# A change to a kernel

A Trainium2 kernel in raw Bass. Each change is traced through the code before it is run; then its result is given, and at the end why.

## The inputs

From the reference program:

~~~python
kernel_name = 'mk_gnn_ffn_d4_gnn_r16_f70b1a'
~~~

The reference program's inputs, by name, type and shape:

~~~text
x: float32 [3125, 256]
src: int32 [103125]
dst: int32 [103125]
edge_attr_64: float32 [103125, 64]
edge_type_8: int32 [103125]
edge_weight: float32 [103125]
node_type_4: int32 [3125]
L0_gnn_w: float32 [256, 256]
L0_gnn_b: float32 [256]
L0_ffn_sW1: float32 [256, 256]
L0_ffn_sb1: float32 [256]
L0_ffn_sW2: float32 [256, 128]
L0_ffn_sb2: float32 [128]
L0_ffn_sW3: float32 [128, 256]
L0_ffn_sb3: float32 [256]
L0_ffn_eW1: float32 [4, 256, 128]
L0_ffn_eb1: float32 [4, 128]
L0_ffn_eW2: float32 [4, 128, 64]
L0_ffn_eb2: float32 [4, 64]
L0_ffn_eW3: float32 [4, 64, 256]
L0_ffn_eb3: float32 [4, 256]
L0_ffn_gW: float32 [256, 4]
L0_ffn_gb: float32 [4]
L1_gnn_k_linears: float32 [4, 256, 256]
L1_gnn_q_linears: float32 [4, 256, 256]
L1_gnn_v_linears: float32 [4, 256, 256]
L1_gnn_a_linears: float32 [4, 256, 256]
L1_gnn_relation_att: float32 [8, 4, 64, 64]
L1_gnn_relation_msg: float32 [8, 4, 64, 64]
L1_gnn_relation_pri: float32 [8, 4]
L1_gnn_skip: float32 [4]
L1_ffn_gamma: float32 [256]
L1_ffn_beta: float32 [256]
L1_ffn_Wr: float32 [256, 8]
L1_ffn_br: float32 [8]
L1_ffn_W1: float32 [8, 256, 512]
L1_ffn_b1: float32 [8, 512]
L1_ffn_W2: float32 [8, 512, 256]
L1_ffn_b2: float32 [8, 256]
L2_gnn_Wq: float32 [256, 256]
L2_gnn_Wk: float32 [256, 256]
L2_gnn_Wv: float32 [256, 256]
L2_gnn_W1: float32 [64, 256]
L2_gnn_b1: float32 [256]
L2_gnn_W2: float32 [256, 8]
L2_gnn_b2: float32 [8]
L2_gnn_Wo: float32 [256, 256]
L2_gnn_bo: float32 [256]
L2_ffn_Wr: float32 [256, 8]
L2_ffn_br: float32 [8]
L2_ffn_ln_g: float32 [8, 256]
L2_ffn_ln_b: float32 [8, 256]
L2_ffn_W1: float32 [8, 256, 1024]
L2_ffn_b1: float32 [8, 1024]
L2_ffn_W2: float32 [8, 1024, 256]
L2_ffn_b2: float32 [8, 256]
L3_gnn_W: float32 [256, 256]
L3_gnn_a_src: float32 [256]
L3_gnn_a_dst: float32 [256]
L3_gnn_bias: float32 [256]
L3_ffn_Wr: float32 [256, 8]
L3_ffn_br: float32 [8]
L3_ffn_W1: float32 [8, 256, 256]
L3_ffn_b1: float32 [8, 256]
L3_ffn_g1: float32 [8, 256]
L3_ffn_be1: float32 [8, 256]
L3_ffn_m1: float32 [8, 256]
L3_ffn_v1: float32 [8, 256]
L3_ffn_W2: float32 [8, 256, 256]
L3_ffn_b2: float32 [8, 256]
L3_ffn_g2: float32 [8, 256]
L3_ffn_be2: float32 [8, 256]
L3_ffn_m2: float32 [8, 256]
L3_ffn_v2: float32 [8, 256]
L3_ffn_Wo: float32 [8, 256, 256]
L3_ffn_bo: float32 [8, 256]
~~~

## The kernel

This version passes the check below. Parts that the changes do not touch are left out, as marked.

~~~python
from contextlib import ExitStack
import numpy as np
import concourse.bass as bass
from concourse import mybir
F32 = mybir.dt.float32
BF16 = mybir.dt.bfloat16
I32 = mybir.dt.int32
ACT = mybir.ActivationFunctionType
ALU = mybir.AluOpType
AX = mybir.AxisListType
P = 128
NODES, EDGES, D = 3125, 103125, 256
# ... lines 13 to 16 left out
CHUNKS = -(-EDGES // P)
EPAD = CHUNKS * P
# ... lines 19 to 40 left out
EDGE_ROWS = -(-CHUNKS // P)
# ... lines 42 to 62 left out
    def sb(self, name, shape, dt=F32):
        return self.stack.enter_context(self.nc.sbuf_tensor(self._name(name), shape, dt))
    def ps(self, name, shape, dt=F32):
        return self.stack.enter_context(self.nc.psum_tensor(self._name(name), shape, dt))
    def sem(self, name):
        s = self.nc.alloc_semaphore(self._name(name))
        self.sems.append(s)
        return s
class Chain:
    def __init__(self, eng, sem):
        self.eng, self.sem, self.n, self.base = eng, sem, 0, 0
# ... lines 74 to 77 left out
def setup(k):
    nc = k.nc
    k.x = nc.alloc_sbuf_tensor("x_res", [P, TILES, D], F32)
    k.ident = nc.alloc_sbuf_tensor("ident", [P, P], F32)
# ... lines 82 to 97 left out
        k.weight = lanes.sb("edge_w", [P, CHUNKS])
# ... lines 99 to 101 left out
def edge_records(k, records):
    nc, a = k.nc, k.a
    R = EDGE_ROWS
    spans = [(r, r * P, min(P, CHUNKS - r * P)) for r in range(R)]
    with k.phase() as ph:
# ... lines 107 to 110 left out
        turned = [ph.ps(f"turned{r}", [P, 512]) for r in range(R)]
        type_in, loaded, made, typed = (ph.sem(n) for n in ("type_in", "loaded", "made", "typed"))
        full, filled, stored, padded = (ph.sem(n) for n in ("full", "filled", "stored", "padded"))
        with nc.Block() as block:
            @block.sync
            def _(sp):
                sp.dma_start(etype[:, :], a["etype_lanes"]).then_inc(type_in, 16)
                for n, row in enumerate((a["src_row"], a["dst_rows"].rearrange("p i -> (p i)").rearrange("(o e) -> o e", o=1))):
                    for r, c, m in spans:
                        sp.dma_start(ends[0:m, r, n, :], row[:, c * P:(c + m) * P].rearrange("o (c e) -> (o c) e", e=P)
                                     ).then_inc(loaded, 16)
                sp.wait_ge(padded, 2)
                sp.dma_start(records[0:1, :], outer[0:1, :]).then_inc(stored, 16)
                sp.dma_start(records[1 + EPAD:1 + EPAD + P, :], outer[:, :]).then_inc(stored, 16)
# ... lines 125 to 128 left out
                sp.wait_ge(stored, 16 * (2 + R))
            @block.gpsimd
            def _(pool):
                pool.memset(outer[:, :], 0).then_inc(padded, 1)
                pool.wait_ge(padded, 1)
                pool.memset(outer[:, 1:2], NO_NODE).then_inc(padded, 1)
                pool.memset(fields[:, :, :, :], 0).then_inc(made, 1)
            @block.vector
            def _(dve):
                dve.wait_ge(type_in, 16)
                dve.tensor_copy(etype_f[:, :], etype[:, :]).then_inc(typed, 1)
                dve.wait_ge(loaded, 32 * R)
                dve.wait_ge(made, 1)
# ... lines 142 to 148 left out
            def _(pe):
                pe.wait_ge(typed, 1)
                for r, c, m in spans:
                    pe.transpose(turned[r][0:m, 0:P], etype_f[:, c:c + m], k.ident[:, :]).then_inc(full, 1)
def align_edges(k):
    nc, a = k.nc, k.a
    Q, T = SLOT_ROWS, TILES
# ... lines 156 to 161 left out
    with k.phase() as ph:
# ... lines 163 to 180 left out
        turned = [ph.ps(f"turned{q}", [P, 512]) for q in range(4)]
        consts, counted, summed, chained = (ph.sem(n) for n in ("consts", "counted", "summed", "chained"))
        placed, gathered, unpacked = ph.sem("placed"), ph.sem("gathered"), ph.sem("unpacked")
        tabled, loaded, rowed = (ph.sem(n) for n in ("tabled", "loaded", "rowed"))
        full, copied = ph.sem("full"), ph.sem("copied")
        with nc.Block() as block:
            @block.gpsimd
            def _(pool):
                pool.memset(ones[:, :], 1.0).then_inc(consts, 1)
                pool.memset(ones_c[:, :], 1.0).then_inc(consts, 1)
                pool.iota(chunk[:, :], [[1, Q]], base=0, channel_multiplier=Q,
                          allow_small_or_imprecise_dtypes=True).then_inc(consts, 1)
                pool.wait_ge(placed, 1)
                for q in range(Q):
                    pool.indirect_dma_start(
                        out=records[:, q, :, :].rearrange("p e f -> p (e f)"), out_offset=None, in_=edge_record,
                        in_offset=bass.IndirectOffsetOnAxis(ap=start_i[:, q:q + 1], axis=0)).then_inc(gathered, 16)
            @block.vector
            def _(dve):
# ... lines 200 to 254 left out
                for n in range(2):
                    for q in range(Q):
                        m = n * Q + q
                        dve.wait_ge(full, m + 1)
                        dve.tensor_copy(indices[:, n, q::Q], turned[m % 4][:, 0:SLOTS // Q]).then_inc(copied, 1)
                dve.wait_ge(copied, 2 * Q)
                dve.tensor_copy(k.slot_index[:, :], indices[:, 1, :])
                B = SLOT_BATCH
# ... lines 263 to 276 left out
            def _(pe):
                pe.wait_ge(counted, 1)
                pe.matmul(total[:, 0:T], ones[:, :], below[:, :], start=True, stop=True).then_inc(summed, 1)
                pe.wait_ge(unpacked, 1)
                for n, rows in enumerate((src, typed)):
                    for q in range(Q):
                        m = n * Q + q
                        if m >= 4:
                            pe.wait_ge(copied, m - 3)
                        pe.transpose(turned[m % 4][:, 0:P], rows[:, q, :], k.ident[:, :]).then_inc(full, 1)
            @block.sync
            def _(sp):
# ... lines 289 to 292 left out
                sp.dma_start(k.slot_tile[0:1, :], tile_dram[:, 0:SLOTS // RUN]).then_inc(loaded, 16)
# ... lines 294 to 306 left out
                sp.wait_ge(loaded, 16)
# ... lines 308 to 314 left out
WINDOWS = -(-(CHUNKS + NODE_GROUPS) // WINDOW_UNITS)
UNITS = WINDOWS * WINDOW_UNITS
# ... lines 317 to 320 left out
BLOCK_SLOTS = (BLOCK_WINDOWS - 1) * WINDOW_UNITS + WINDOW_SLOTS
GROUP_SLOTS = UNITS + BLOCK_SLOTS - CHUNKS + WINDOW_SLOTS
def edge_units(k, ph, lane_b, key_b, unit_w, places, evicts, bases):
    nc, a = k.nc, k.a
    R, N = EDGE_ROWS, UNITS
    Q = 4
    W = -(-N // Q)
    spans = [(r, r * P, min(P, CHUNKS + 1 - r * P)) for r in range(R)]
    parts = [(q, q * W, min(W, N - q * W)) for q in range(Q)]
# ... lines 330 to 336 stand in the diff
        ints, lane, key = inner.sb("ints", [P, R, P], I32), inner.sb("lane", [P, R, P]), inner.sb("key", [P, R, P])
        limit, limit_i = inner.sb("limit", [P, 2, R]), inner.sb("limit_i", [P, 2, R], I32)
        shift = inner.sb("chunk_shift", [P, R])
        chosen = inner.sb("chosen", [P, R, N])
        group, slot = inner.sb("group", [1, 1 + N]), inner.sb("slot", [1, WINDOWS, WINDOW_UNITS])
        base, block = inner.sb("base", [1, padded]), inner.sb("block_base", [1, 1 + BLOCKS])
        offset, carry = inner.sb("offset", [1, BLOCKS, BLOCK_WINDOWS]), inner.sb("carry", [1, BLOCKS, BLOCK_WINDOWS])
        sizes = ((0, NODES_EACH), (1, SLOT_COLS))
        lane_ps = [inner.ps(f"lane{q}", [P, 512]) for q in range(Q)]
        key_ps = [inner.ps(f"key{q}", [P, 512]) for q in range(Q)]
# ... lines 347 to 352 stand in the diff
                rows = (a["src_row"], a["dst_rows"].rearrange("p i -> (p i)").rearrange("(o e) -> o e", o=1))
                sp.wait_ge(made, 3)
                for n, row in enumerate(rows):
                    for r, c, m in spans:
# ... lines 357 to 366 stand in the diff
                        "o (c e) -> (o c) e", e=P)).then_inc(loaded, 16)
            @body.gpsimd
            def _(pool):
                pool.memset(ends[:, R - 1, :, :], NO_NODE).then_inc(made, 1)
                pool.memset(ends[:, 0, 2, :], 0).then_inc(made, 1)
                pool.memset(weight[:, R - 1, :], 0.0).then_inc(made, 1)
                pool.iota(chunk[:, :], [[P, R]], base=0, channel_multiplier=1,
                          allow_small_or_imprecise_dtypes=True).then_inc(made, 1)
                pool.iota(numbers[:, :], [[1, N]], base=0, channel_multiplier=0,
                          allow_small_or_imprecise_dtypes=True).then_inc(made, 1)
            @body.vector
# ... lines 378 to 384 stand in the diff
                step(dve.tensor_copy(dstf[:, :, :], ends[:, :, 1, :]))
                step(dve.tensor_copy(limit[:, 1, :], dstf[:, :, P - 1]))
                step(dve.tensor_scalar(limit[:, :, :], limit[:, :, :], float(NODES - 1), None, ALU.min))
                step(dve.tensor_scalar(limit[:, :, :], limit[:, :, :], float(FIFTH), None, ALU.mult))
                step(dve.tensor_copy(limit_i[:, :, :], limit[:, :, :]))
                step(dve.tensor_scalar(limit_i[:, :, :], limit_i[:, :, :], FIFTH_BITS, None, ALU.logical_shift_right))
                step(dve.tensor_copy(limit[:, :, :], limit_i[:, :, :]))
                step(dve.tensor_tensor(limit[:, :, :], limit[:, :, :], chunk[:, :].unsqueeze(1).to_broadcast([P, 2, R]), ALU.add))
                step(dve.tensor_scalar(limit[:, 1, :], limit[:, 1, :], 1.0, None, ALU.add))
                step(dve.tensor_scalar(shift[:, :], chunk[:, :], float(CHUNKS), 2.0 * N, ALU.is_ge, ALU.mult))
# ... lines 395 to 399 left out
                step(dve.tensor_tensor(key[:, :, :], key[:, :, :], shift[:, :].unsqueeze(2).to_broadcast([P, R, P]), ALU.add))
                dve.sem_inc(valued, 1)
                for r, c, m in spans:
# ... lines 403 to 408 left out
                for q, at, n in parts:
                    dve.scalar_tensor_tensor(key_b[:, at:at + n], numbers[:, at:at + n], -float(PAIR_ROWS),
                                             key_ps[q][:, 0:n], ALU.mult, ALU.add).then_inc(keyed, 1)
# ... lines 412 to 432 left out
                    every = (slice(0, 1),) + (slice(None),) * (len(rows.shape) - 1)
                    step(dve.tensor_scalar(rows[every], rows[every], 0.0, None, ALU.max))
                by_window = "o b j -> o (b j)"
                for n, size in sizes:
                    dve.tensor_scalar(evicts[0:1, :, n, :], offset[0:1, :, :], float(size), None, ALU.mult)
                    dve.tensor_scalar(bases[0:1, :, n], block[0:1, 1:], float((NODES_EACH, 1)[n]), None, ALU.mult)
                    step(dve.tensor_scalar(places[0:1, :, WINDOW_UNITS + n], carry[0:1, :, :].rearrange(by_window)[:, 0:WINDOWS],
                                           float(size), None, ALU.mult))
                dve.wait_ge(weighed, 1)
# ... lines 442 to 449 stand in the diff
                    for values, out in ((lane, lane_ps), (key, key_ps)):
                        for q, at, n in parts:
                            ins = pe.matmul(out[q][:, 0:n], values[0:m, r, :], chosen[0:m, r, at:at + n],
                                            start=r == 0, stop=r == R - 1)
                ins.then_inc(summed, 1)
                for q, at, n in parts:
                    pe.wait_ge(taken, q + 1)
                    for r, c, m in spans:
                        ins = pe.matmul(lane_ps[q][0:1, 0:n], chunk[0:m, r:r + 1], chosen[0:m, r, at:at + n],
                                        start=r == 0, stop=r == R - 1)
                ins.then_inc(counted, 1)
                for q, at, n in parts:
                    pe.wait_ge(keyed, q + 1)
                    for r, c, m in spans:
                        ins = pe.matmul(key_ps[q][:, 0:n], weight[0:m, r, :], chosen[0:m, r, at:at + n],
                                        start=r == 0, stop=r == R - 1)
                ins.then_inc(weighed, 1)
def edge_matrices(k):
    nc = k.nc
    U, C, E, W = WINDOW_UNITS, PAIR_ROWS, NODES_EACH, WINDOW_SLOTS
    k.counts = nc.dram_tensor("edge_counts", [P, TILES, GROUP_SLOTS * E], F32, kind="Internal").ap()
    k.pair_weights = nc.dram_tensor("pair_weights", [C, GROUP_SLOTS, P], F32, kind="Internal").ap()
    with k.phase() as ph:
# ... lines 473 to 485 left out
        made, lanes_hot, keys_hot, lanes_wide, keys_weighed = (
            ph.sem(n) for n in ("made", "lanes_hot", "keys_hot", "lanes_wide", "keys_weighed"))
# ... lines 488 to 490 left out
        with nc.Block() as block:
            @block.gpsimd
            def _(pool):
                pool.memset(none[:, :], 0.0).then_inc(made, 1)
                pool.memset(count_stage[:, :, :, :], 0.0).then_inc(made, 1)
                for w in range(WINDOWS):
                    shape = [P, U, C]
                    pool.wait_ge(keys_hot, w + 1)
                    pool.tensor_tensor(key_w[:, w % 2, :, :], hot_key[:, w % 2, :, :],
                                       unit_w[:, w * U:(w + 1) * U].unsqueeze(2).to_broadcast(shape), ALU.mult
                                       ).then_inc(keys_weighed, 1)
            @block.vector
            def _(dve):
                dve.tensor_copy(iota_b[:, :], k.lane_iota[:, :]).then_inc(made, 1)
                dve.memset(weight_stage[:, :, :], 0.0).then_inc(made, 1)
                for window in (count_ps, weight_ps):
                    dve.memset(window[:, :, :], 0.0).then_inc(made, 1)
                dve.wait_ge(made, 6)
# ... lines 509 to 517 left out
            def _(pe):
# ... lines 519 to 527 left out
                pe.wait_ge(made, 6)
# ... lines 529 to 558 left out
            def _(act):
                regs = [[act.alloc_register(ph._name(f"evict{n}_{j}")) for j in range(BLOCK_WINDOWS)] for n in range(2)]
                def widen(w):
                    act.wait_ge(lanes_hot, w + 1)
                    act.activation(lane_f[:, w % 2, :, :], hot_lane[:, w % 2, :, :], ACT.Copy).then_inc(lanes_wide, 1)
                act.wait_ge(made, 6)
                widen(0)
                for w in range(WINDOWS):
# ... lines 567 to 578 left out
                    act.activation(out, counted.rearrange("p g (e s) -> p s g e", s=TILES), ACT.Copy).then_inc(count_kept, 1)
# ... lines 580 to 585 left out
                    act.activation(weight_stage[0:C, b % 2, bass.ds(at, W * P)],
                                   weight_ps[0:C, :, :].rearrange("p b c -> p (b c)"), ACT.Copy).then_inc(weight_kept, 1)
# ... lines 588 to 619 left out
class EdgeMLP:
    def __init__(self, k, ph):
# ... lines 622 to 634 left out
        self.padded = ph.sem("edge_padded")
    def load_weights(self, sp):
# ... lines 637 to 640 left out
        sp.wait_ge(self.padded, 2)
# ... lines 642 to 644 left out
    def pad_weights(self, pool):
        pool.memset(self.w2[:, :, :], 0.0).then_inc(self.padded, 1)
        pool.memset(self.b2[:, :], 0.0).then_inc(self.padded, 1)
# ... lines 648 to 683 left out
def edge_tables(k):
    nc, a = k.nc, k.a
    with k.phase() as ph:
        loaded, made, chained = ph.sem("loaded"), ph.sem("made"), ph.sem("chained")
# ... lines 688 to 702 left out
        with nc.Block() as block:
            @block.sync
            def _(sp):
                sp.dma_start(k.dst[:, :], a["dst_lanes"]).then_inc(loaded, 16)
                sp.dma_start(k.weight[:, :], a["weight_lanes"]).then_inc(loaded, 16)
                sp.dma_start(k.src[:, :], a["src_lanes"]).then_inc(loaded, 16)
                sp.dma_start(k.x[:, :, :], a["x_lanes"]).then_inc(x_in, 16)
                sp.wait_ge(x_in, 16)
            @block.gpsimd
            def _(pool):
                pool.memset(k.ident[:, :], 0.0).then_inc(made, 1)
                pool.iota(k.lane_iota[:, :], [[1, P]], base=0, channel_multiplier=0,
                          allow_small_or_imprecise_dtypes=True).then_inc(made, 1)
                pool.iota(k.lane_col[:, :], [[0, 1]], base=0, channel_multiplier=1,
                          allow_small_or_imprecise_dtypes=True).then_inc(made, 1)
                pool.wait_ge(made, 3)
                pool.affine_select(out=k.ident[:, :], in_=k.ident[:, :], compare_op=ALU.not_equal, fill=1.0,
                                   base=0, pattern=[[-1, P]], channel_multiplier=1).then_inc(made, 1)
                pool.memset(zeros[:, :], 0.0).then_inc(zeroed, 1)
                pool.wait_ge(zeroed, 1)
                pool.dma_start(k.edge_bias[:, EPAD:EPAD + P], zeros[:, :]).then_inc(tail_cleared, 16)
                pool.wait_ge(tail_cleared, 16)
            @block.vector
            def _(dve):
                step = Chain(dve, chained)
                dve.wait_ge(loaded, 48)
                dve.wait_ge(made, 3)
# ... lines 730 to 759 left out
                dve.wait_ge(made, 4)
                dve.tensor_copy(deg[:, :], deg[:, :]).then_inc(made, 1)
                dve.wait_ge(made, 6)
                step(dve.tensor_tensor(k.dinv[:, :], k.dinv[:, :], has[:, :], ALU.mult))
            @block.scalar
            def _(act):
                act.wait_ge(made, 5)
                act.activation(k.dinv[:, :], deg[:, :], ACT.Sqrt).then_inc(made, 1)
# ... lines 768 to 786 left out
def node_tiles(k, ph, src, width, load, rhs, evacuate, store=None, stores=0, xT=None, links=0,
# ... lines 788 to 793 left out
    turned = [ph.ps(f"turned{i}", [P, 512]) for i in range(8 - 3 * banks)]
# ... lines 795 to 801 left out
    with nc.Block() as block:
        @block.sync
        def _(sp):
            weights_count.append(load(sp, weights_in))
            if store:
                with sp.Fori(0, bodies) as i:
                    for u in range(UNROLL):
                        t = i * UNROLL + u
                        sp.wait_ge(product_out, t + 2)
                        store(sp, t, stage[:, u, :], stored[u])
                for u in range(UNROLL):
                    sp.wait_ge(stored[u], 16 * stores * bodies)
# ... lines 814 to 829 left out
            def _(pool):
                with pool.Fori(0, bodies) as i:
                    for u in range(UNROLL):
                        t = i * UNROLL + u
                        pool.wait_ge(ringT_full, t + 1)
                        pool.tensor_copy(xT[:, :, bass.ds(t * P, P)], ringT[:, u, :, :]).then_inc(kept, 1)
        @block.tensor
        def _(pe):
            pe.wait_ge(weights_in, weights_count[0])
            with pe.Fori(0, bodies) as i:
                for u in range(UNROLL):
                    t = i * UNROLL + u
                    pe.wait_ge(ring_full, t + 1)
                    pe.wait_ge(ringT_full, i * UNROLL + max(0, u - len(turned) + 1))
# ... lines 844 to 872 left out
def normal_tiles(k, ph, src, xn, width, load, rhs, evacuate, store=None, stores=0, xT=None, links=0,
# ... lines 874 to 876 left out
    N = 1 if again is None else 2
# ... lines 878 to 883 left out
    turned = [ph.ps(f"turned{i}", [P, 512]) for i in range(8 - 3 * banks)]
# ... lines 885 to 899 left out
    with nc.Block() as block:
        @block.sync
        def _(sp):
            weights_count.append(load(sp, weights_in))
            if affine:
                for n in range(2):
                    sp.dma_start(gb[:, n, :], affine[n].to_broadcast([P, D])).then_inc(affine_in, 16)
            if store:
                for t in range(TILES):
                    sp.wait_ge(product_out, t + 1)
                    store(sp, t, stage[:, t % U, :], stored[t % U])
                for u in range(U):
                    sp.wait_ge(stored[u], 16 * stores * G)
# ... lines 913 to 961 left out
            def _(pool):
                pool.wait_ge(affine_in, 32)
                for g in range(G):
                    pool.wait_ge(normal[1], (g + 1) * U)
                    pool.tensor_tensor(xn[:, span(g), :], xn[:, span(g), :],
                                       gb[:, 0, :].unsqueeze(1).to_broadcast([P, U, D]), ALU.mult).then_inc(gained, 1)
        @block.tensor
        def _(pe):
            pe.wait_ge(weights_in, weights_count[0])
            for g in range(G):
                for t in tiles_of(g):
# ... lines 973 to 976 left out
                    if t >= len(turned):
                        pe.wait_ge(ringT_full, t - len(turned) + 1)
# ... lines 979 to 1058 left out
    RING, S, E = 6, STEP_NODES, NODES_EACH
# ... lines 1060 to 1102 left out
            def _(pool):
                mlp.pad_weights(pool)
            @block.scalar
            def _(act):
                act.sem_inc(mlp.h_out, HIDDEN_BANKS)
                act.sem_inc(mlp.r_out, 1)
                act.wait_ge(mlp.w_in, 16 * (4 + JOBS))
                for b in range(BATCHES):
                    for col in range(2):
                        for kk in range(KK):
                            mlp.activate(act, b, col, kk)
                    mlp.keep(act, b, b % 2)
# ... lines 1115 to 1177 left out
def gate_weights(k, logits, gates, experts, kind, bias=None, chosen=None):
# ... lines 1179 to 1182 left out
    with k.phase() as ph:
# ... lines 1184 to 1188 left out
        loaded, consts, chained, exps, exp_in = (ph.sem(n) for n in ("loaded", "consts", "chained", "exps", "exp_in"))
        n_exp = {"softmax": 1, "top2": 1, "top2_of_softmax": 2, "top2_renormalized": 1}[kind]
        with nc.Block() as block:
            @block.sync
            def _(sp):
                sp.dma_start(br[:, :], bias.to_broadcast([P, E])).then_inc(loaded, 16)
            @block.gpsimd
            def _(pool):
                pool.memset(low[:, :, :], 1.0).then_inc(consts, 1)
                pool.wait_ge(consts, 1)
                pool.affine_select(out=low[:, :, :], in_=low[:, :, :], compare_op=ALU.is_gt, fill=0.0,
                                   base=0, pattern=[[1, E], [-1, E]], channel_multiplier=0).then_inc(consts, 1)
            @block.scalar
            def _(act):
                for n in range(n_exp):
                    act.wait_ge(exp_in, n + 1)
                    act.activation(work[:, :, :], work[:, :, :], ACT.Exp).then_inc(exps, 1)
            @block.vector
            def _(dve):
# ... lines 1208 to 1218 left out
                dve.wait_ge(loaded, 16)
# ... lines 1220 to 1306 left out
            def _(sp):
                if E > 2:
                    with sp.Fori(1, E // 2) as pair:
                        for s in range(2):
                            e = pair * 2 + s
                            sp.wait_ge(out_full, e * TILES)
                            ahead.load(sp, e, s)
# ... lines 1314 to 1444 left out
            def _(sp):
                sp.dma_start(d.nodes.rearrange("(t p) d -> p t d", p=P), xn[:, :, :]).then_inc(nodes_stored, 16)
                sp.dma_start(d.out_bias[:, :, :], out_bias.rearrange("o (e d) -> o e d", e=E).to_broadcast([P, E, D])
                             ).then_inc(d.second_part_in, 16)
                for e in range(E):
                    sp.dma_start(d.second_part[:, e, :], second_part[e, :, :]).then_inc(d.second_part_in, 16)
                sp.wait_ge(nodes_stored, 16)
# ... lines 1452 to 1543 left out
def expert_blocks(k, d, first_part):
    nc = k.nc
    E, C, H, NB = d.experts, d.chunks, d.hidden, d.blocks
    UNITS = 4
    AHEAD = C + UNITS - 1
    with k.phase() as ph:
# ... lines 1550 to 1554 left out
        t_ps = ph.ps("turned", [P, KK, BLOCK])
# ... lines 1556 to 1560 left out
        turned, xT_full, loading = ph.sem("turned"), ph.sem("xT_full"), ph.sem("loading")
# ... lines 1562 to 1571 left out
        with nc.Block() as block:
            @block.sync
            def _(sp):
                reg = sp.alloc_register(ph._name("expert"))
                def load(s, u, turn, left):
                    sp.wait_ge(unit_out, s * C + (UNITS - 1))
                    sp.sem_inc(loading, 1)
                    e = expert_of(sp, reg, s)
                    sp.dma_start(w1[:, u, :], first_part[bass.ds(e, 1), :, :].rearrange("o p c -> (o p) c")
                                 ).then_inc(w1_in[u], 16)
                blocks(sp, load)
            @block.gpsimd
            def _(pool):
                def gather(s):
                    if s > 1:
                        pool.wait_ge(turned, s - 1)
# ... lines 1588 to 1645 left out
            def _(act):
                act.sem_inc(unit_out, AHEAD)
                def hidden(s, u, turn, left):
                    act.wait_ge(out_full, s * 2 + 2)
                    for c in range(C):
                        act.wait_ge(unit_full, s * C + (c + 1))
                        act.activation(hid[:, u, c, :], units[c % UNITS][:, 0:BLOCK], ACT.Gelu,
                                       bias=w1[:, u, d.bias_at + c:d.bias_at + c + 1]).then_inc(unit_out, 1)
                blocks(act, hidden)
# ... lines 1655 to 1695 left out
            def _(sp):
                load(sp, 0)
            @block.scalar
            def _(act):
                load(act, 1)
            @block.vector
            def _(dve):
                for g in range(GROUPS):
                    dve.wait_ge(got_in[g], 16 * 2)
                    for n in range(2):
                        if n == 1:
                            dve.wait_ge(added, (2 * g + 1) * UNROLL)
                        for t in range(g * UNROLL, (g + 1) * UNROLL):
                            xt = k.x[:, t, :]
                            dve.scalar_tensor_tensor(xt, got[:, n, t, :], d.gates[:, n, t:t + 1], xt, ALU.mult, ALU.add
                                                     ).then_inc(added, 1)
# ... lines 1712 to 1726 left out
def load_small(k, pairs):
    with k.phase() as ph:
        loaded = ph.sem("loaded")
        with k.nc.Block() as block:
            @block.sync
            def _(sp):
                for dst, src in pairs:
                    sp.dma_start(dst, src).then_inc(loaded, 16)
                sp.wait_ge(loaded, 16 * len(pairs))
def attention_pass(k, table, qs, heads, sums, bias=None):
    nc = k.nc
    H, B, HD, NB, U = heads, SLOT_BATCH, D // heads, SLOT_BATCHES, SLOT_UNIT
    W, R, E = H * (HD + 1), B * H, U * P
# ... lines 1740 to 1744 left out
    with k.phase() as ph:
# ... lines 1746 to 1761 left out
        bank = ph.ps("small", [P, 512])
# ... lines 1763 to 1795 left out
        with nc.Block() as block:
# ... lines 1797 to 1925 left out
            def _(pe):
# ... lines 1927 to 1981 left out
                def turn_ends(t):
# ... lines 1983 to 1985 left out
                    pe.transpose(ends_ps[:, R:2 * R], top[:, 0:1], k.ident[0:R, 0:R]).then_inc(ends_full, 1)
# ... lines 1987 to 2060 left out
            def _(dve):
# ... lines 2062 to 2076 left out
                dve.tensor_scalar(minus_ident[:, :], k.ident[:, :], -1.0, None, ALU.mult).then_inc(cleared, 1)
# ... lines 2078 to 2091 left out
                def reduce(t, n, made=GROUPS // 2):
                    b = number(t)
                    dve.wait_ge(q_out, b * GROUPS + (n * (GROUPS // 2) + made + QUERY_BANKS))
# ... lines 2095 to 2219 left out
def normalized_sums(k, sums, heads, out):
    HD = D // heads
# ... lines 2222 to 2225 left out
            def _(dve):
                step = Chain(dve, chained)
                step(dve.tensor_scalar(share[:, :, :], sums[:, :, :, HD], 0.5, None, ALU.max))
                step(dve.reciprocal(share[:, :, :], share[:, :, :]))
                for t in range(TILES):
                    ins = dve.tensor_tensor(out[:, t, :].rearrange("p (h d) -> p h d", h=heads), sums[:, t, :, 0:HD],
                                            share[:, t, :].unsqueeze(2).to_broadcast([P, heads, HD]), ALU.mult)
                step(ins)
class TypedWeights:
    def __init__(self, k, ph):
# ... lines 2236 to 2238 left out
        self.loaded, self.zeroed, self.blocked = ph.sem("typed_loaded"), ph.sem("blocks_zeroed"), ph.sem("blocks_in")
    def clear(self, pool):
        pool.memset(self.blocks[:, :, :, :, :], 0.0).then_inc(self.zeroed, 1)
    def begin(self, sp, a):
        HD = D // L1_HEADS
        sp.dma_start(self.weights[:, :, :, :, :], a["L1_gnn_w"]).then_inc(self.loaded, 16)
        sp.dma_start(self.pri[:, :, :], a["L1_gnn_pri"]).then_inc(self.loaded, 16)
# ... lines 2246 to 2259 left out
def order_types(k, ph, order, ahead, gains, eps=1e-5):
# ... lines 2261 to 2281 left out
        ph.sem(n) for n in ("measured", "spreads", "rooted", "inverse", "scaled", "normal"))
    hot_full, inverse_full, nodes_stored = ph.sem("hot_full"), ph.sem("inverse_full"), ph.sem("nodes_stored")
    HD = D // L1_HEADS
    with nc.Block() as block:
        @block.sync
        def _(sp):
            sp.dma_start(types[:, :], a["type_lanes"]).then_inc(typed, 16)
            sp.dma_start(skip[:, :], a["L1_gnn_skip"].to_broadcast([P, E])).then_inc(skipped, 16)
            ahead.begin(sp, a)
            for g in range(G):
                sp.wait_ge(normal, (g + 1) * U)
                sp.dma_start(order.nodes[g * GROUP:(g + 1) * GROUP, :].rearrange("(t p) d -> p t d", p=P),
                             xn[:, g * U:(g + 1) * U, :]).then_inc(nodes_stored, 16)
            sp.wait_ge(nodes_stored, 16 * G)
# ... lines 2296 to 2335 left out
        def _(dve):
# ... lines 2337 to 2412 left out
            dve.wait_ge(ahead.loaded, 32)
# ... lines 2414 to 2419 left out
def typed_tables(k, ahead, order, qs, table):
    nc = k.nc
    HD = D // L1_HEADS
# ... lines 2423 to 2427 left out
    with k.phase() as ph:
# ... lines 2429 to 2436 left out
        t_ps, q_ps = ph.ps("turned", [P, 2, KK, P]), ph.ps("q", [P, 2, D])
# ... lines 2438 to 2440 left out
        turned, xT_full, q_full, q_out = (ph.sem(n) for n in ("turned", "xT_full", "q_full", "q_out"))
        kv_full, kv_out, r_full = (ph.sem(n) for n in ("kv_full", "kv_out", "r_full"))
        outs, stored = [ph.sem(f"related_out{n}") for n in range(2)], [ph.sem(f"stored{n}") for n in range(2)]
        loaded = [ph.sem(f"queries_in{n}") for n in range(2)]
# ... lines 2445 to 2449 left out
        with nc.Block() as block:
            @block.gpsimd
            def _(pool):
                def gather(p):
                    if p >= RING:
                        pool.wait_ge(turned, p - RING + 1)
# ... lines 2456 to 2484 left out
            def _(sp):
                for n in range(KEPT):
                    sp.wait_ge(kept[n], 32 * len(range(n, COUPLES, KEPT)))
                for g in range(G):
                    if g >= 2:
                        sp.wait_ge(less, 2 * g - 3)
                    sp.dma_start(loads[g % 2], order.queries[g * GROUP:(g + 1) * GROUP, :].rearrange("(t p) d -> p t d", p=P)
                                 ).then_inc(loaded[g % 2], 16)
            @block.scalar
            def _(act):
                def keep_turned(p):
                    act.wait_ge(turned, p + 1)
                    act.activation(xT[:, 2 * p:2 * p + 2, :, :], t_ps[:, :, :, :], ACT.Copy).then_inc(xT_full, 1)
                def keep_kv(u):
                    act.wait_ge(kv_full, u + 1)
                    act.activation(kvT[:, u % 2, :, :, :], kv_ps[u % 2][:, :, :, :], ACT.Copy).then_inc(kv_out, 1)
                def cast(g, m):
                    if m == 0:
                        act.wait_ge(loaded[g % 2], 16 * (g // 2 + 1))
# ... lines 2504 to 2507 left out
                    act.activation(parts(g)[m], value, ACT.Copy).then_inc(part, 1)
# ... lines 2509 to 2511 left out
                for s in range(NU):
# ... lines 2513 to 2516 left out
                    for j in range(0, J, 2):
# ... lines 2518 to 2521 left out
                        act.activation(stage[:, s % 2, :, n, o * P + g * HD:o * P + (g + 1) * HD], r_ps[j % 4][:, :, :],
                                       ACT.Copy).then_inc(outs[0], 1)
# ... lines 2524 to 2531 left out
            def _(dve):
# ... lines 2533 to 2550 left out
                dve.wait_ge(ahead.loaded, 32)
# ... lines 2552 to 2570 left out
            def _(pe):
# ... lines 2572 to 2575 left out
                def turn(p):
# ... lines 2577 to 2582 left out
                    ins.then_inc(turned, 1)
# ... lines 2584 to 2615 left out
                pe.wait_ge(ahead.loaded, 32)
# ... lines 2617 to 2627 left out
def layer1_gnn(k):
    nc, a = k.nc, k.a
    H, HD = L1_HEADS, D // L1_HEADS
# ... lines 2631 to 2658 left out
def layer2_gnn(k):
    nc, a = k.nc, k.a
    H = 8
    HD = D // H
# ... lines 2663 to 2705 left out
SPAN_TILES = 3
SPAN = SPAN_TILES * P
def gat_dense(k, ha, scores):
    nc, a = k.nc, k.a
    spans = [(0, 1)] + [(t, min(SPAN_TILES, TILES - t)) for t in range(1, TILES, SPAN_TILES)]
    RING, OUT_BANKS, AHEAD, STORES = 3, 6, 20, 3
    src_scores, dst_scores = scores[:, 0, :], scores[:, 1, :]
    with k.phase() as ph:
# ... lines 2714 to 2724 left out
        turned_ps, row_ps = ph.ps("turned", [P, 512]), ph.ps("row", [P, 512])
        made, loaded, counts_in = ph.sem("made"), ph.sem("loaded"), [ph.sem(f"counts_in{n}") for n in range(STORES)]
        measured, gauged, widened, limited, chained = (
            ph.sem(n) for n in ("measured", "gauged", "widened", "limited", "chained"))
        maxed, joined, turned, lowered, row_full, row_out = (
            ph.sem(n) for n in ("maxed", "joined", "turned", "lowered", "row_full", "row_out"))
# ... lines 2731 to 2738 left out
        with nc.Block() as block:
            @block.sync
            def _(sp):
                for g, (t, n) in enumerate(spans):
                    if g >= STORES:
                        sp.wait_ge(weighted, number(g - STORES + 1, 0))
                    sp.dma_start(counts[:, g % STORES, :, 0:n * P], k.counts[:, :, t * P:(t + n) * P]).then_inc(counts_in[g % STORES], 16)
                    if g == 0:
                        sp.dma_start(bias[:, :], a["L3_gnn_bias"].to_broadcast([P, D])).then_inc(loaded, 16)
                sp.wait_ge(loaded, 16)
            @block.gpsimd
            def _(pool):
                pool.memset(ones[:, :], 1.0).then_inc(made, 1)
            @block.scalar
            def _(act):
                act.wait_ge(ready, 1)
                for g, (t, n) in enumerate(spans):
                    for r, source in enumerate((row_ps, turned_ps)):
                        act.wait_ge(row_full, 2 * g + r + 1)
                        act.activation(rows[:, g % 2, r, 0:n * P], source[:, 0:n * P], ACT.Copy).then_inc(row_out, 1)
# ... lines 2759 to 2764 left out
            def _(pe):
                def turn(g):
# ... lines 2767 to 2772 left out
                    ins.then_inc(turned, 1)
# ... lines 2774 to 2789 left out
                pe.wait_ge(made, 1)
                pe.wait_ge(measured, 1)
                pe.transpose(row_ps[0:2, 0:P], outer[:, :], k.ident[:, :]).then_inc(gauged, 1)
# ... lines 2793 to 2805 left out
            def _(dve):
# ... lines 2807 to 2829 left out
                def lower(g):
                    t, n = spans[g]
                    dve.wait_ge(turned, g + 1)
# ... lines 2833 to 2895 left out
                dve.wait_ge(loaded, 16)
# ... lines 2897 to 2917 left out
def layer3_gnn(k):
    nc, a = k.nc, k.a
    with k.phase() as ph:
        scores, ha = ph.sb("scores", [P, 2, TILES]), ph.sb("h_one", [P, TILES, D + 1])
        with k.phase() as middle:
# ... lines 2923 to 2925 left out
            with k.phase() as inner:
                ps, folded, copied = inner.ps("folded", [P, 512]), inner.sem("folded"), inner.sem("copied")
                filled = inner.sem("filled")
                with nc.Block() as block:
                    @block.gpsimd
                    def _(pool):
                        pool.memset(ha[:, :, D:D + 1], 1.0).then_inc(filled, 1)
                        pool.wait_ge(filled, 1)
                    @block.tensor
                    def _(pe):
                        for kk in range(KK):
                            for o in range(KK):
                                ins = pe.matmul(ps[:, 2 * kk:2 * kk + 2], wo[:, o, kk * P:(kk + 1) * P], att[:, o, :],
                                                start=o == 0, stop=o == KK - 1)
                        ins.then_inc(folded, 1)
                    @block.vector
                    def _(dve):
                        dve.wait_ge(folded, 1)
                        for kk in range(KK):
                            ins = dve.tensor_copy(wt[:, kk, D:D + 2], ps[:, 2 * kk:2 * kk + 2])
                        ins.then_inc(copied, 1)
                        dve.wait_ge(copied, 1)
# ... lines 2948 to 2969 left out
            def _(sp):
                sp.dma_start(bs[:, :, :], a["L0_ffn_sb"]).then_inc(biases_in, 16)
                sp.dma_start(be[:, :, :], a["L0_ffn_eb"]).then_inc(biases_in, 16)
                shared.begin(sp)
                experts.begin(sp)
# ... lines 2975 to 2996 left out
def layer3_ffn(k):
    nc, a = k.nc, k.a
    E, C = 8, len(EXPERTS3.chunks)
    with k.phase() as ph:
# ... lines 3001 to 3006 left out
            def _(sp):
                for t, n in ((b, "b"), (g, "g"), (be, "be"), (m, "m"), (v, "v")):
                    sp.dma_start(t[:, :, :], a[f"L3_ffn_{n}"]).then_inc(norms_in, 16)
                experts.begin(sp)
        with k.phase() as inner:
            xn = inner.sb("xn", [P, TILES, D])
            routed(k, xn, xT, a["L3_ffn_Wr"], E, logits)
        gate_weights(k, logits, gates, E, "softmax", a["L3_ffn_br"])
        with k.phase() as inner:
            chained, rooted = inner.sem("chained"), inner.sem("rooted")
            with nc.Block() as block:
                @block.vector
                def _(dve):
                    step = Chain(dve, chained)
                    dve.wait_ge(norms_in, 80)
                    dve.tensor_scalar(v[:, :, :], v[:, :, :], 1e-3, None, ALU.add).then_inc(rooted, 1)
                    dve.wait_ge(rooted, 2)
                    step(dve.reciprocal(v[:, :, :], v[:, :, :]))
                    step(dve.tensor_tensor(g[:, :, :], g[:, :, :], v[:, :, :], ALU.mult))
                    step(dve.tensor_tensor(b[:, :, :], b[:, :, :], m[:, :, :], ALU.subtract))
                    step(dve.tensor_tensor(b[:, :, :], b[:, :, :], g[:, :, :], ALU.mult))
                    step(dve.tensor_tensor(b[:, :, :], b[:, :, :], be[:, :, :], ALU.add))
                @block.scalar
                def _(act):
                    act.wait_ge(rooted, 1)
                    act.activation(v[:, :, :], v[:, :, :], ACT.Sqrt).then_inc(rooted, 1)
# ... lines 3033 to 3047 left out
            def _(sp):
                full = NODES // P
                sp.dma_start(out[0:full * P, :].rearrange("(t p) d -> p t d", p=P), k.x[:, 0:full, :]
                             ).then_inc(stored, 16)
                sp.dma_start(out[full * P:NODES, :], k.x[0:NODES - full * P, full, :]).then_inc(stored, 16)
                sp.wait_ge(stored, 32)
def lay_out(i):
    o = {}
    def padded(a, rows, fill=0):
        a = np.asarray(a)
        return np.concatenate([a, np.full((rows - a.shape[0],) + a.shape[1:], fill, a.dtype)])
    def lanes(a, fill=0):
        return np.ascontiguousarray(padded(a, EPAD, fill).reshape(CHUNKS, P).T)
    def halves(w):
        w = np.asarray(w)
        s = w.shape
        w = w.reshape(s[:-2] + (s[-2] // P, P, s[-1]))
        return np.ascontiguousarray(np.swapaxes(w, -3, -2))
    def row(b):
        return np.ascontiguousarray(np.asarray(b).reshape(1, -1))
    o["x_lanes"] = np.ascontiguousarray(padded(i["x"], NPAD).reshape(TILES, P, D).transpose(1, 0, 2))
    o["src_row"] = row(padded(i["src"], EPAD))
# ... lines 3070 to 3076 stand in the diff
        cols = []
        for w in matrices:
            w = np.asarray(w)
            w = w.reshape((-1,) + w.shape[-2:])
            rows = -(-w.shape[1] // P) * P
            w = np.concatenate([w, np.zeros((w.shape[0], rows - w.shape[1], w.shape[2]), w.dtype)], axis=1)
            cols.append(halves(w).reshape(w.shape[0], P, -1))
        return np.ascontiguousarray(np.concatenate(cols, axis=2))
    def columns(*vectors):
# ... lines 3086 to 3099 left out
    o["type_lanes"] = np.ascontiguousarray(padded(i["node_type_4"], NPAD).reshape(TILES, P).T)
# ... lines 3101 to 3106 left out
    o["L1_gnn_skip"] = row(i["L1_gnn_skip"])
    o["dst_rows"] = np.ascontiguousarray(padded(i["dst"], EPAD, NO_NODE).reshape(P, CHUNKS))
    o["attr"] = np.ascontiguousarray(padded(i["edge_attr_64"], EPAD).T)
# ... lines 3110 to 3114 left out
    o["L2_gnn_Wo"], o["L2_gnn_bo"] = halves(i["L2_gnn_Wo"]), row(i["L2_gnn_bo"])
    o["L3_gnn_W"], o["L3_gnn_WT"] = halves(i["L3_gnn_W"]), halves(np.asarray(i["L3_gnn_W"]).T)
    o["L3_gnn_att"] = halves(np.stack([np.asarray(i["L3_gnn_a_src"]), np.asarray(i["L3_gnn_a_dst"])], axis=1))
    o["L3_gnn_bias"] = row(i["L3_gnn_bias"])
    o["L0_ffn_gW"], o["L0_ffn_gb"] = halves(i["L0_ffn_gW"]), row(i["L0_ffn_gb"])
    o["L0_ffn_sW"] = packed(i["L0_ffn_sW1"], i["L0_ffn_sW2"], i["L0_ffn_sW3"])
    o["L0_ffn_eW"] = packed(i["L0_ffn_eW1"], i["L0_ffn_eW2"], i["L0_ffn_eW3"])
    o["L0_ffn_sb"], o["L0_ffn_sb3"] = columns(i["L0_ffn_sb1"], i["L0_ffn_sb2"]), row(i["L0_ffn_sb3"])
    o["L0_ffn_eb"], o["L0_ffn_eb3"] = columns(i["L0_ffn_eb1"], i["L0_ffn_eb2"]), row(i["L0_ffn_eb3"])
    o["L1_ffn_gamma"], o["L1_ffn_beta"] = row(i["L1_ffn_gamma"]), row(i["L1_ffn_beta"])
    o["L1_ffn_Wr"], o["L1_ffn_br"] = halves(i["L1_ffn_Wr"]), row(i["L1_ffn_br"])
# ... lines 3126 to 3132 left out
    o["L1_ffn_second"], o["L1_ffn_b2"] = packed(i["L1_ffn_W2"]), row(i["L1_ffn_b2"])
    o["L2_ffn_Wr"], o["L2_ffn_br"] = halves(i["L2_ffn_Wr"]), row(i["L2_ffn_br"])
    o["L2_ffn_first"] = first_parts(i["L2_ffn_W1"], i["L2_ffn_b1"], i["L2_ffn_ln_g"], i["L2_ffn_ln_b"])
    o["L2_ffn_second"], o["L2_ffn_b2"] = packed(i["L2_ffn_W2"]), row(i["L2_ffn_b2"])
# ... lines 3137 to 3153 left out
~~~

## The check

Each version is built for the chip and then run in the instruction-level simulator with its race detector on. The run must end, and the outputs must be finite and agree with the reference within bounds. A version can fail by a data race, a semaphore race, a deadlock, NaN or inf, wrong values, a read of memory that it has not written, or a refusal by the build. The simulator fills memory that was never written with NaN and refuses most reads of bytes that still belong to an earlier tile.

## Change 1, to the kernel above

~~~diff
--- before.py
+++ after.py
@@ -330,7 +330,7 @@
     padded = BLOCKS * BLOCK_WINDOWS
     with k.phase() as inner:
         ends = inner.sb("ends", [P, R, 3, P], I32)
-        weight = inner.sb("weight", [P, R, P])
+        weight, by_lane = inner.sb("weight", [P, R, P]), inner.sb("weight_by_lane", [P, CHUNKS])
         chunk = inner.sb("chunk", [P, R])
         numbers = inner.sb("unit_numbers", [P, N])
         srcf, dstf, tilef = (inner.sb(n, [P, R, P]) for n in ("srcf", "dstf", "tilef"))
@@ -347,6 +347,7 @@
         loaded, made, chained = inner.sem("loaded"), inner.sem("made"), inner.sem("chained")
         valued, picked, summed, taken, counted = (inner.sem(n) for n in ("valued", "picked", "summed", "taken", "counted"))
         keyed, weighed = inner.sem("keyed"), inner.sem("weighed")
+        weight_in, turned, weight_rows = inner.sem("weight_in"), inner.sem("turned"), inner.sem("weight_rows")
         with nc.Block() as body:
             @body.sync
             def _(sp):
@@ -357,10 +358,7 @@
                         real = min(m, CHUNKS - c)
                         sp.dma_start(ends[0:real, r, n, :], row[:, c * P:(c + real) * P].rearrange("o (c e) -> (o c) e", e=P)
                                      ).then_inc(loaded, 16)
-                for r, c, m in spans:
-                    real = min(m, CHUNKS - c)
-                    sp.dma_start(weight[0:real, r, :], a["weight_row"][:, c * P:(c + real) * P].rearrange("o (c e) -> (o c) e", e=P)
-                                 ).then_inc(loaded, 16)
+                sp.dma_start(by_lane[:, :], a["weight_lanes"]).then_inc(weight_in, 16)
                 for r, c, m in spans:
                     first = 0 if r else 1
                     sp.dma_start(ends[first:m, r, 2, :], rows[1][:, (c + first - 1) * P:(c + m - 1) * P].rearrange(
@@ -378,7 +376,7 @@
             def _(dve):
                 step = Chain(dve, chained)
                 dve.wait_ge(made, 5)
-                dve.wait_ge(loaded, 16 * 4 * R)
+                dve.wait_ge(loaded, 16 * 3 * R)
                 dve.tensor_copy(limit[:, 0, :], ends[:, :, 2, P - 1])
                 dve.tensor_copy(srcf[:, :, :], ends[:, :, 0, :])
                 dve.tensor_scalar(ints[:, :, :], ends[:, :, 0, :], 7, None, ALU.logical_shift_right)
@@ -442,8 +440,22 @@
                 for q, at, n in parts:
                     ins = dve.tensor_copy(unit_w[:, at:at + n], key_ps[q][:, 0:n])
                 step(ins)
+            @body.scalar
+            def _(act):
+                act.wait_ge(made, 5)
+                for r, c, m in spans:
+                    real = min(m, CHUNKS - c)
+                    act.wait_ge(turned, min(R, (r // 4 + 1) * 4))
+                    act.activation(weight[0:real, r, :], key_ps[r // 4][0:real, r % 4 * P:(r % 4 + 1) * P], ACT.Copy
+                                   ).then_inc(weight_rows, 1)
             @body.tensor
             def _(pe):
+                pe.wait_ge(weight_in, 16)
+                for r, c, m in spans:
+                    real = min(m, CHUNKS - c)
+                    pe.transpose(key_ps[r // 4][0:real, r % 4 * P:(r % 4 + 1) * P], by_lane[:, c:c + real], k.ident[:, :]
+                                 ).then_inc(turned, 1)
+                pe.wait_ge(weight_rows, R)
                 pe.wait_ge(valued, 1)
                 for r, c, m in spans:
                     pe.wait_ge(picked, r + 1)
@@ -3070,7 +3082,6 @@
     o["src_lanes"] = lanes(i["src"])
     o["dst_lanes"] = lanes(i["dst"], NO_NODE)
     o["weight_lanes"] = lanes(i["edge_weight"])
-    o["weight_row"] = row(padded(i["edge_weight"], EPAD))
     o["L0_gnn_w"] = halves(i["L0_gnn_w"])
     o["L0_gnn_b"] = row(i["L0_gnn_b"])
     def packed(*matrices):
~~~

### Trace

1. Hunks in order.
 - Hunk 1: adds `by_lane`, SBUF F32 `[P, CHUNKS]`, next to `weight`.
 - Hunk 2: adds semaphores `weight_in`, `turned`, `weight_rows`.
 - Hunk 3: on sync, replaces R loads of `a["weight_row"]` into `weight` (on `loaded`) with one load of `a["weight_lanes"]` into `by_lane` (on `weight_in`).
 - Hunk 4: the vector wait on `loaded` goes from `16 * 4 * R` to `16 * 3 * R`.
 - Hunk 5: adds a scalar stream copying `key_ps[0..1]` to `weight`, and R transposes plus two new waits at the head of the tensor stream.
 - Hunk 6: drops the input `weight_row`.

2. Constants. 103125 / 128 rounds up to CHUNKS = 806, so EPAD = 103168 and R = 7. Spans use CHUNKS + 1 = 807: r = 0..5 have m = 128, and r = 6 has c = 768, m = 39, `real = min(39, 38)` = 38.

3. Count on `loaded`. The two endpoint rows issue 2 * 7 = 14 DMAs and the shifted `ends[first:m, r, 2, :]` loads issue 7. The total is 21 * 16 = 336, and the new wait is 16 * 3 * 7 = 336. Could the wait pass with a DMA outstanding? It equals the full sum of everything on that semaphore, so all 16 increments of each must have arrived. The vector engine's reads of `ends` all come after it, which is covered.

4. The load of `by_lane`. `lanes` gives `reshape(CHUNKS, P).T`, shape [128, 806], so `by_lane[e, c] = w[c*128 + e]`. The destination is the whole tensor, with no unwritten column. `pe.wait_ge(weight_in, 16)` is the full increment of the only DMA on that semaphore. The first reader is the PE, behind that wait.

5. Transposes, by hand.
 - r = 0: output `key_ps[0][0:128, 0:128]`, input `by_lane[:, 0:128]`, identity 128x128.
 - r = 3: output `key_ps[0][0:128, 384:512]`, ending exactly at column 512, one 2 KiB bank.
 - r = 4: `key_ps[1][0:128, 0:128]`.
 - r = 6: `key_ps[1][0:38, 256:384]`, input `by_lane[:, 768:806]`, which ends at the last column.
 The contraction is 128 partitions on both operands, and the output is F32, matching the input. All operands start at partition 0. `edge_records` has the same form over the same chunk widths, ending at 38.

6. Is the result the old layout? Output row j, column e of span c is `by_lane[e, c+j]` = w[(c+j)*128 + e]. The removed load put `weight_row[(c+j)*128 + e]` at `weight[j, r, e]`, with the same zero padding to EPAD. The values agree.

7. PSUM conflict between ScalarE reads and TensorE writes. For r = 0..3 the scalar wait is `min(7, 4)` = 4, so the four writes of `key_ps[0]` are complete; PE may meanwhile write only `key_ps[1]`. For r = 4..6 the wait is `min(7, 8)` = 7, so all transposes are done. The increments ride on the transposes, which the Trainium skill's TensorE page says complete in program order. What stops the first real matmul, which writes `lane_ps` and `key_ps`, from overlapping the copies? `pe.wait_ge(weight_rows, R)` needs all seven copies complete, each with its own increment. Every one of the 7 scalar reads therefore ends before the first `key` matmul.

8. VectorE and these banks. Its first printed read of `key_ps` is in the `keyed` loop. The `taken` lines between are left out, but `summed` is incremented only after matmuls issued behind `weight_rows`. Before that no valid sum exists for it to read. The printed vector head reads only `ends`, `chunk` and temporaries.

9. Flags. The Trainium skill's PSUM page says `first_mm` clears a whole bank's bits, not data. Four transposes in one bank accumulate nothing, so clears between them lose nothing. The later group on each `key_ps[q]` has `start=r == 0`, clearing again. Inside one bank only one group is open, because each q has its own bank. Old transposed columns are overwritten by that first matmul over 0:n, and the readers take 0:n only.

10. Writes to `weight`. Pool zeros `weight[:, 6, :]` as its third `made` increment. Formerly the sync wait `made, 3` ordered it before the load. Now `act.wait_ge(made, 5)` requires all five pool increments, so the memset precedes every copy. Rows 0..37 of slot 6 are then copied, and row 38 keeps the zero needed by the m = 39 matmul. Slots 0..5 receive all 128 rows. Is `weight[0:39, 6, :]` ordered for the PE? `weight_rows` = 7 follows the copies, which follow `made`, so both writers precede the `weighed` matmuls.

11. Removed ordering. The old weight loads reached the PE through the vector engine's `loaded` wait. The replacement is the direct `weight_rows` wait. Whether left-out vector lines read `weight` is not visible; the printed use is only on the PE.

12. Cycles. Sync waits only for `made` 3, from Pool, which waits for nothing. The scalar stream needs `made` 5 and `turned`. The PE reaches `weight_rows` after issuing all seven transposes, whose only prerequisite is `weight_in`. The vector engine increments `valued` independently of both. No engine in this chain waits back on the PE's later work, so the waits drain.

13. Semaphore discipline. `turned` has only PE increments, `weight_rows` only ACT, and `weight_in` one DMA. `made` gets one more waiter, at its final value 5. None can be met by a foreign increment.

14. Identity. `k.ident` is allocated in `setup` outside any phase and filled in `edge_tables`, the same block that fills `k.lane_iota`, which `edge_matrices` already reads. The order of the top-level calls is left out; that shared producer supports it being ready.

15. Legality and space. ScalarE reads PSUM and writes SBUF in F32, starting at partition 0, which is allowed. `by_lane` adds 806 * 4 = 3224 bytes per partition. The total cannot be formed because the outer buffers of `edge_matrices` are left out. No PSUM tensor is added to the eight banks. No printed line still reads `a["weight_row"]`.

16. Weighing. No fault emerges on the printed lines. The riskiest new access is the reuse of `key_ps[0]` and `key_ps[1]` as transpose scratch; `pe.wait_ge(weight_rows, R)` closes it against the later matmuls, and the 4/7 thresholds close it against the transposes. The residue is SBUF space and unseen readers of `weight`. The forecast is that the version will pass.

Verdict before the run: it passes the check (chance of passing: 90 in 100).

### Result

The version passed the check. It also gave the right result on a Trainium2 chip.

## Why change 1 passed

A near version failed with a data race:

~~~text
PsumBankConflict: PSUM bank conflict (core 0): Activation READ(key0_132) and the earlier PE WRITE(key0_132) both use PSUM bank 4, partitions 0-31, and nothing orders them: the earlier instruction is PE instruction #834 and engine Activation is only synchronized with PE instructions through #831.
Prior Instruction I-883 :  PE Matmult out=[dt.float32@key0_132_set+384:[[512, 128], [1, 128]]] in=[dt.float32@ident_set:[[128, 128], [1, 128]], dt.float32@weight_by_lane_109_set+384:[[806, 128], [1, 128]]] start_tensor_calc=True stop_tensor_calc=True is_transpose=True tile_size=(128, 128) tile_position=(0, 0)  update:S[turned_147]++1
[cut]
~~~

From that version to this one:

~~~diff
--- before.py
+++ after.py
@@ -446,5 +446,5 @@
                 for r, c, m in spans:
                     real = min(m, CHUNKS - c)
-                    act.wait_ge(turned, r + 1)
+                    act.wait_ge(turned, min(R, (r // 4 + 1) * 4))
                     act.activation(weight[0:real, r, :], key_ps[r // 4][0:real, r % 4 * P:(r % 4 + 1) * P], ACT.Copy
                                    ).then_inc(weight_rows, 1)
~~~

The riskiest place is the borrowed scratch: `key_ps[r // 4]` packs four transposes in one bank, while ScalarE empties slices of it. Disjoint columns do not help. The PSUM page states that two engines on one bank and 32-partition quadrant collide whatever columns they touch.

The line that holds is `act.wait_ge(turned, min(R, (r // 4 + 1) * 4))`. For r = 0 to 3 it waits for 4, so all PE writes of `key_ps[0]` are complete. For r = 4 to 6 it waits for 7, so those of `key_ps[1]` are too. Afterwards `pe.wait_ge(weight_rows, R)` keeps the matmuls off both banks until all seven copies are done.

The near version waited for `turned, r + 1`. Its message names the fourth transpose (`key0_132_set+384`, PE #834) against an Activation read of `key0_132`. The scalar engine was synchronized only through #831, three PE instructions earlier: the first transpose, so the read is the r = 0 copy. The values copied were already written; only the bank was shared. The bound of four per bank is the one difference between the two versions, and this version passed in the simulator and on the chip.

The trace in hindsight. Step 7 decided it: it set the thresholds 4 and 7 against the two banks and closed the later reuse with `weight_rows`. The near version's message confirms the need for the threshold on `key_ps[0]`; it does not test the `weight_rows` wait. Recounted: 21 DMAs give 336, seven spans, the last of 38 real rows, four slices to column 512, and five printed `made` increments. 

Steps 8, 11, 14 and 15 leaned on left-out lines: vector use of `key_ps` before the keyed loop, other readers of `weight`, the order of the top-level calls, and the SBUF total. The pass shows that none of these broke this version.

To carry over. When several transposes are packed into one PSUM bank, with none of them waiting for a drain in between, and another engine drains it, check that the first drain waits for the last write to that bank and quadrant, not just for its own slice, and that the next writer waits for the last drain.
